# A change to a kernel

A Trainium2 kernel in raw Bass. Each change is traced through the code before it is run; then its result is given, and at the end why.

## The inputs

From the reference program:

~~~python
kernel_name = 'mk_xattn_seq_d2_seqx_r4_f3f353'
~~~

The reference program's inputs, by name, type and shape:

~~~text
x: float32 [8, 100, 512]
ctx_2048: float32 [8, 361, 512]
L0_xattn_w_q: float32 [512, 512]
L0_xattn_w_k: float32 [512, 512]
L0_xattn_w_v: float32 [512, 512]
L0_xattn_w_o: float32 [512, 512]
L0_xattn_alpha: float32 []
L1_xattn_ln1_scale: float32 [512]
L1_xattn_ln1_offset: float32 [512]
L1_xattn_wq1: float32 [512, 2048]
L1_xattn_bq1: float32 [2048]
L1_xattn_wk1: float32 [512, 2048]
L1_xattn_bk1: float32 [2048]
L1_xattn_wv1: float32 [512, 2048]
L1_xattn_bv1: float32 [2048]
L1_xattn_wo1: float32 [2048, 512]
L1_xattn_bo1: float32 [512]
L1_xattn_bias_k1: float32 [1, 1, 16, 128]
L1_xattn_bias_v1: float32 [1, 1, 16, 128]
L1_xattn_ln2_scale: float32 [512]
L1_xattn_ln2_offset: float32 [512]
L1_xattn_wq2: float32 [512, 2048]
L1_xattn_bq2: float32 [2048]
L1_xattn_wk2: float32 [512, 2048]
L1_xattn_bk2: float32 [2048]
L1_xattn_wv2: float32 [512, 2048]
L1_xattn_bv2: float32 [2048]
L1_xattn_wo2: float32 [2048, 512]
L1_xattn_bo2: float32 [512]
L1_xattn_bias_k2: float32 [1, 1, 16, 128]
L1_xattn_bias_v2: float32 [1, 1, 16, 128]
L1_xattn_ln_mlp_scale: float32 [512]
L1_xattn_ln_mlp_offset: float32 [512]
L1_xattn_w_fc1: float32 [512, 2048]
L1_xattn_b_fc1: float32 [2048]
L1_xattn_w_fc2: float32 [2048, 512]
L1_xattn_b_fc2: float32 [512]
~~~

## The kernel

This version passes the check below. Parts that the changes do not touch are left out, as marked.

~~~python
from contextlib import ExitStack
import numpy as np
import concourse.bass as bass
from concourse import mybir
F32 = mybir.dt.float32
F32R = mybir.dt.float32r
ACT = mybir.ActivationFunctionType
ALU = mybir.AluOpType
AX_X = mybir.AxisListType.X
P = 128
B, L, D = 8, 100, 512
S = 361
T = S + 1
H = 16
DC = D // P
HALVES = 2
TURNS = HALVES
NB = B // HALVES
N = NB * L
NQ = N // 2
CH = 121
CHUNKS = [(0, CH), (CH, CH), (2 * CH, T - 2 * CH)]
LAYERS = 2
PAIRS = H // 2
STEPS = 2 * NB
FB = 16
QUADS = FB // 4
EPS = 1e-5
HEAD_SCALE = float(P) ** -0.5
FULL_SCALE = float(D) ** -0.5
BQ, BK, BV, BIAS_K = range(4)
Y_BANKS = (3, 4, 5, 6, 7, 3, 4, 5)
WQ, WK, WV, WO = range(4)
SCALE_COL, OFFSET_COL, RES_COL = range(3)
def build(nc, xT_d, ctxT_d, ctx_d, l0w_d, alpha_d, pair_w_d, cols_d, rows_d, norm_d, mlp_w_d, mlp_b_d, out_d):
    with ExitStack() as ctx:
        def sb(name, shape, dt=F32, stack=ctx):
            return stack.enter_context(nc.sbuf_tensor(name, shape, dt))
        def split(name, shape, stack=ctx):
            return sb(name + "_hi", shape, F32R, stack), sb(name + "_lo", shape, F32R, stack)
        def sem(name):
            return ctx.enter_context(nc.semaphore(name))
# ... lines 43 to 106 left out
        psum = ctx.enter_context(nc.psum_tensor("psum", [P, 8, 512], F32))
        bank = [psum[:, j, :] for j in range(8)]
        K_BANK, S_BANK, PT_BANK = 0, 1, 2
        U_BANK = 3
        Q_BANKS = (7, 5)
        O_BANKS, LAST_O_BANKS = (6, 7), (0, 7)
        def u_banks(a, first):
            return psum[:, U_BANK + 2 * a:U_BANK + 2 * a + 2, first * 2 * L:(first + 1) * 2 * L]\
                .rearrange("p m (u q) -> p m u q", q=L)
        def sems(names):
            return [sem(n) for n in names.split()]
# ... lines 118 to 136 left out
        s_mm, s_max, s_neg, s_exp, s_rcp, s_norm = sems("s_mm s_max s_neg s_exp s_rcp s_norm")
        pt_mm, pt_hi_s, pt_lo_s, pb_s, u_mm, u_side_s, u_sum, u_hi_s, u_lo_s = sems(
            "pt_mm pt_hi_s pt_lo_s pb_s u_mm u_side_s u_sum u_hi_s u_lo_s")
        o_mm, o_hi_s, o_lo_s, y_mm, y_add = sems("o_mm o_hi_s o_lo_s y_mm y_add")
        mstage_ld = [sem(f"mstage_ld{j}") for j in range(4)]
        w1_hi_s, w2_hi_s, w1_ready, w2_ready, mlp_b_ready = sems("w1_hi_s w2_hi_s w1_ready w2_ready mlp_b_ready")
        g_mm, g_gelu, g_hi_s, g_lo_s, m_mm, m_add = sems("g_mm g_gelu g_hi_s g_lo_s m_mm m_add")
        landed = sem("landed")
        def wait(eng, s, base, local, first):
            if first and local <= 0:
                return
            eng.wait_ge(s, base + local)
        def chunk(ap, c):
            return ap[:, c * P:(c + 1) * P]
        def piece(n):
            return slice(n * NQ, (n + 1) * NQ)
        def added(half, l):
            return half * (LAYERS * PAIRS * 8) + l * (PAIRS * 8) + TURNS * DC
        def batch(b):
            return slice(b * L, (b + 1) * L)
        def ends_apart(eng, count, body):
            body(0, True, False)
            with eng.Fori(1, count - 1) as index:
                body(index, False, False)
            body(count - 1, False, True)
        def x_is(half, blocks):
            return half * (LAYERS + 1) + (blocks + 1)
        def ctx_parts(half):
            return half * NB + TURNS * NB
        def steps_before(sb_, i, first):
            return (sb_, i, first) if i >= 0 else (sb_ - STEPS, i + STEPS, False)
        block = ctx.enter_context(nc.Block())
        @block.sync
        def _(sp):
            def load_ctx(turn, b, done):
                if done is not None:
                    sp.wait_ge(ct_lo_s, done)
                sp.dma_start(ct_stage[:, :, :], ctxT_d[turn * NB + b]).then_inc(ct_ld, 16)
                if done is not None:
                    sp.wait_ge(cr_lo_s, done)
                rows = ctx_d[turn * NB + b]
                sp.dma_start(cr_stage[1:CH, 0, :], rows[0:CH - 1, :]).then_inc(cr_ld, 16)
                sp.dma_start(cr_stage[0:CH, 1, :], rows[CH - 1:2 * CH - 1, :]).then_inc(cr_ld, 16)
                sp.dma_start(cr_stage[0:CH - 1, 2, :], rows[2 * CH - 1:S, :]).then_inc(cr_ld, 16)
            sp.dma_start(xT[:, :, :], xT_d[0]).then_inc(x_ld[0], 16)
            sp.wait_ge(cr_clear, 1)
            load_ctx(0, 0, None)
            sp.dma_start(alpha_col[:, :], alpha_d.partition_broadcast(P)).then_inc(alpha_ld, 16)
            sp.dma_start(cols[:, :, :], cols_d).then_inc(cols_ld, 16)
# ... lines 186 to 190 left out
            for b in range(NB):
                load_ctx(1, b, NB + b)
            sp.wait_ge(y_add, DC)
            sp.dma_start(out_d[1], xT[:, :, :]).then_inc(landed, 16)
            def load(slot, w, pair_row):
                sp.dma_start(stage[slot][:, :, :],
                             pair_w_d[bass.ds(pair_row * 4 + w, 1)].rearrange("o p u n -> (o p) u n"))\
                  .then_inc(stage_ld[slot], 16)
# ... lines 199 to 209 left out
                    def load_wo(pair):
                        sp.wait_ge(wv_done, (pg + pair) * 2 + 2)
                        load(0, WO, l * PAIRS + pair)
                    def load_pair(pair, first, last):
                        if not first:
                            load_wo(pair - 1)
                        sp.wait_ge(wk_done, (pg + pair) * 2 + 2)
                        load(1, WQ, l * PAIRS + (pair + 1))
                        sp.wait_ge(wq_done, (pg + pair) * 2 + 4)
                        load(1, WK, l * PAIRS + (pair + 1))
                        wait(sp, wo_done, (pg + pair) * 2, 0, first)
                        load(0, WV, l * PAIRS + pair)
                        if not first:
                            sp.wait_ge(dv_lo_s, pg + pair)
                        sp.dma_start(vb_rows[:, :, :], rows_d[bass.ds(l * PAIRS + pair, 1)]).then_inc(vb_ld, 16)
# ... lines 225 to 228 left out
                def ctx_again(b):
                    load_ctx(0, b, half * NB + (TURNS * NB + b))
# ... lines 231 to 257 left out
        def _(pool):
            def copy(out, in_):
                return nc.gpsimd.tensor_tensor(out, in_, zero_col[0:in_.shape[0], :].broadcast_to(tuple(in_.shape)), ALU.add)
# ... lines 261 to 268 left out
            def ctx_rows_lo(b, done):
                pool.wait_ge(cr_hi_s, done + 1)
                nc.gpsimd.tensor_tensor(r_lo[0:CH, 3 * b:3 * b + 3, :], cr_stage[0:CH, :, :],
                                        r_hi[0:CH, 3 * b:3 * b + 3, :].bitcast(F32), ALU.subtract).then_inc(cr_lo_s, 1)
            def split_one(hi, lo, slot, u, hi_s, done, pairs_before):
                copy(hi, stage[slot][:, u, :]).then_inc(hi_s, 1)
                pool.wait_ge(hi_s, pairs_before * 2 + (u + 1))
                nc.gpsimd.tensor_tensor(lo, stage[slot][:, u, :], hi.bitcast(F32), ALU.subtract).then_inc(done, 1)
# ... lines 277 to 285 left out
            with pool.Fori(0, HALVES) as half:
                with pool.Fori(0, LAYERS) as l:
# ... lines 288 to 290 left out
                    def split_wq(pair, first):
                        pool.wait_ge(stage_ld[1], (pg + pair) * 32 + 16)
                        for u in range(2):
                            wait(pool, q_mm, (pg + pair) * 2, u - 1, first)
                            split_one(wq_hi[:, u, :], wq_lo[:, u, :], 1, u, wq_hi_s, wq_done, pg + pair)
                    def split_wk(pair, first):
                        pool.wait_ge(stage_ld[1], (pg + pair) * 32 + 32)
                        for u in range(2):
                            wait(pool, k_mm, (pg + pair) * STEPS, u - 1, first)
                            split_one(wk_hi[:, u, :], wk_lo[:, u, :], 1, u, wk_hi_s, wk_done, pg + pair)
                    def split_wv(pair, first):
                        pool.wait_ge(stage_ld[0], (pg + pair) * 32 + 16)
                        for u in range(2):
                            wait(pool, o_mm, (pg + pair) * 2, u - 1, first)
                            split_one(wv_hi[:, u, :], wv_lo[:, u, :], 0, u, wv_hi_s, wv_done, pg + pair)
                    def split_wo(pair, u, first):
                        if u == 0:
                            pool.wait_ge(stage_ld[0], (pg + pair) * 32 + 32)
                        wait(pool, y_mm, (pg + pair) * 8, 4 * u, first)
                        split_one(wo_hi[:, :], wo_lo[:, :], 0, u, wo_hi_s, wo_done, pg + pair)
                    def split_last_wo():
                        end = pg + PAIRS
                        pool.wait_ge(s_mm, end * STEPS)
                        split_one(last_wo_hi, last_wo_lo, 0, 1, wo_hi_s, wo_done, end - 1)
                    def split_pair(pair, first, last):
                        if not first:
                            split_wo(pair - 1, 0, isinstance(pair, int) and pair == 1)
                        split_wq(pair + 1, False)
                        if not first:
                            split_wo(pair - 1, 1, False)
                        if last:
                            split_wv(pair, first)
                        split_wk(pair + 1, False)
                        if not last:
                            split_wv(pair, first)
                    split_pair(0, True, False)
                    split_pair(1, False, False)
                    with pool.Fori(2, PAIRS - 1) as pair:
                        split_pair(pair, False, False)
                    split_pair(PAIRS - 1, False, True)
                    split_wo(PAIRS - 1, 0, False)
                    split_last_wo()
                pool.wait_ge(x_ready, x_is(half, LAYERS))
                def w1_low(fb, k):
                    pool.wait_ge(w1_hi_s, fb + (k + 1))
                    nc.gpsimd.tensor_tensor(w1_lo[:, k % 2, :], mlp_stage[k % 4][:, 0, :],
                                            w1_hi[:, k % 2, :].bitcast(F32), ALU.subtract).then_inc(w1_ready, 1)
                def w2_low(fb, k):
                    pool.wait_ge(w2_hi_s, fb + (k + 1))
                    nc.gpsimd.tensor_tensor(w2_lo[:, k % 2, :], mlp_stage[k % 4][:, 1, :],
                                            w2_hi[:, k % 2, :].bitcast(F32), ALU.subtract).then_inc(w2_ready, 1)
                def split_mlp(quad, first, last):
                    fb = half * FB + quad * 4
                    for u in range(4):
                        if not (last and u >= 2):
                            w1_low(fb, u + 2)
                        if not (last and u == 3):
                            w2_low(fb, u + 1)
                        if first and u == 1 or last and u == 0:
                            b = 2 if last else 1
                            ctx_rows_lo(b, half * NB + (TURNS * NB + b))
                w1_low(half * FB, 0)
# ... lines 353 to 358 left out
        def _(pe):
            def mm3(out, w_hi, w_lo, x_hi, x_lo, start=True, stop=True):
                pe.matmul(out, w_hi, x_hi, start=start, stop=False)
                pe.matmul(out, w_hi, x_lo, start=False, stop=False)
                return pe.matmul(out, w_lo, x_hi, start=False, stop=stop)
            def product(out, w_hi, w_lo, x_hi, x_lo):
                for c in range(DC):
                    mm = mm3(out, w_hi(c), w_lo(c), x_hi(c), x_lo(c), start=(c == 0), stop=(c == DC - 1))
                return mm
            def single_head():
# ... lines 369 to 376 left out
                def scores0(turn, b):
                    pe.wait_ge(ct_lo_s, turn * NB + b + 1)
                    ctx_b = slice(b * T, (b + 1) * T)
                    product(bank[4 + b % 2][0:L, 0:T], lambda c: q2_hi[:, c, batch(b)], lambda c: q2_lo[:, c, batch(b)],
                            lambda c: c_hi[:, c, ctx_b], lambda c: c_lo[:, c, ctx_b]).then_inc(ls_mm, 1)
                def turned(turn, b):
                    done = turn * NB + b
                    pe.wait_ge(lu_copied, done + 1)
                    if b >= 1:
                        pe.wait_ge(lu_lo, done)
                    for m in range(DC):
                        mm = pe.transpose(bank[0][:, m * L:(m + 1) * L], chunk(u_rows[0:L, :], m), ident[0:L, 0:L])
                    mm.then_inc(lt_mm, 1)
                for turn in range(TURNS):
                    xs_hi, xs_lo = ((h_hi, h_lo), (x1_hi, x1_lo))[turn]
                    pe.wait_ge(x_lo_s, turn + 1)
                    if turn == 0:
                        pe.wait_ge(lw_lo, DC)
                    else:
                        pe.wait_ge(y_add, DC)
                    for m in range(DC):
                        product(bank[m][:, 0:N], lambda c: chunk(qk_hi[:, c, :], m), lambda c: chunk(qk_lo[:, c, :], m),
# ... lines 399 to 425 left out
                    for m in range(DC):
                        product(bank[m][:, 0:N], lambda c: chunk(vo_hi[:, c, :], m), lambda c: chunk(vo_lo[:, c, :], m),
                                lambda c: h_hi[:, c, :], lambda c: h_lo[:, c, :]).then_inc(ld_mm, 1)
            def norm_sums(k2, between=None):
                for n in range(2):
                    for c in range(DC):
                        mm = pe.matmul(bank[5 + n][:, 0:NQ], mean_w[:, :], xT[:, c, piece(n)], start=(c == 0),
                                       stop=(c == DC - 1))
                    mm.then_inc(n_mean, 1)
                if between is not None:
                    between()
                for n in range(2):
                    pe.wait_ge(n_sq, k2 + n + 1)
                    for c in range(DC):
                        mm = pe.matmul(bank[3 + n][:, 0:NQ], mean_w[:, :], sq[:, n, c, :], start=(c == 0),
                                       stop=(c == DC - 1))
                    mm.then_inc(n_var, 1)
            def layer(half, l):
                ph = half * LAYERS + l
                pe.wait_ge(x_ready, x_is(half, 0) + l)
                def keys(pair, i, first):
                    pg = ph * PAIRS + pair
                    b, u = divmod(i, 2)
                    ctx_b = slice(b * T, (b + 1) * T)
                    if b == 0:
                        pe.wait_ge(wk_done, pg * 2 + (u + 1))
                    wait(pe, k_lo_s, pg * STEPS, i, first)
                    product(bank[K_BANK][:, 0:T], lambda c: chunk(wk_hi[:, u, :], c), lambda c: chunk(wk_lo[:, u, :], c),
                            lambda c: c_hi[:, c, ctx_b], lambda c: c_lo[:, c, ctx_b]).then_inc(k_mm, 1)
                pe.wait_ge(ct_lo_s, ctx_parts(half) - 1)
                norm_sums(half * 6 + l * 2, lambda: keys(0, 0, True))
                keys(0, 1, True)
                pe.wait_ge(n_lo, half * 6 + l * 2 + 2)
                pe.wait_ge(ct_lo_s, ctx_parts(half))
                pe.wait_ge(cr_lo_s, ctx_parts(half))
                def queries(pair2, u):
                    pe.wait_ge(wq_done, pair2 + (u + 1))
                    product(bank[Q_BANKS[u]][:, 0:N], lambda c: chunk(wq_hi[:, u, :], c), lambda c: chunk(wq_lo[:, u, :], c),
                            lambda c: h_hi[:, c, :], lambda c: h_lo[:, c, :]).then_inc(q_mm, 1)
                def prob_rows(st, i, first):
                    pe.wait_ge(s_norm, st + (i + 1))
                    wait(pe, pt_lo_s, st, i, first)
                    for t, (t0, rows) in enumerate(CHUNKS):
                        mm = pe.transpose(bank[PT_BANK][0:rows, t * L:(t + 1) * L], prob[0:L, t0:t0 + rows],
                                          ident[0:L, 0:L])
                    mm.then_inc(pt_mm, 1)
                def attend(st, b, first, added_before=None):
                    pe.wait_ge(pt_lo_s, st + (2 * b + 2))
                    if added_before is not None:
                        pe.wait_ge(y_add, added_before)
                    for m in range(DC):
                        if m % 2 == 0:
                            wait(pe, u_lo_s, st, 2 * b - 1 + m // 2, first)
                        both, low = bank[U_BANK + m][:, 0:4 * L], bank[U_BANK + m][:, 0:2 * L]
                        for t, (_, rows) in enumerate(CHUNKS):
                            w_hi, w_lo = (chunk(part[0:rows, 3 * b + t, :], m) for part in (r_hi, r_lo))
                            if t == 2:
                                pe.matmul(low, w_lo, pT_hi[0:rows, t, :, :], start=False, stop=False)
                            mm = pe.matmul(both, w_hi, pT[0:rows, :, t, :, :], start=(t == 0), stop=(t == 2))
                            if t < 2:
                                pe.matmul(low, w_lo, pT_hi[0:rows, t, :, :], start=False, stop=False)
                        if m % 2 == 1:
                            mm.then_inc(u_mm, 1)
                def outputs_part(pg, u, b0, b1, banks=O_BANKS):
                    columns = slice(b0 * L, b1 * L)
                    out = bank[banks[u]][:, columns]
                    pe.wait_ge(u_lo_s, pg * STEPS - (STEPS - 2 * b1))
                    pe.wait_ge(dv_lo_s, pg)
                    pe.wait_ge(pb_s, pg * NB - (NB - b1))
                    pe.wait_ge(wv_done, pg * 2 - 1 + u)
                    for c in range(DC):
                        mm3(out, chunk(wv_hi[:, u, :], c), chunk(wv_lo[:, u, :], c), u_hi[:, c, u, columns],
                            u_lo[:, c, u, columns], start=(c == 0), stop=False)
                    mm = pe.matmul(out, dv3[:, u * P:(u + 1) * P], pb3[:, u, columns], start=False, stop=True)
                    if b1 == NB:
                        mm.then_inc(o_mm, 1)
                def project(pg, ya, u, st=None, wo=(wo_hi, wo_lo)):
                    pe.wait_ge(o_lo_s, pg * 2 - 1 + u)
                    pe.wait_ge(wo_done, pg * 2 - 1 + u)
                    for m in range(DC):
                        y = u * DC + m
                        if st is not None and y != 4:
                            pe.wait_ge(u_lo_s, st + {0: 1, 1: 1, 2: 2, 3: 2, 5: 3, 6: 3, 7: 4}[y])
                        before = {5: 0, 6: 1, 7: 2}.get(y)
                        if before is not None:
                            pe.wait_ge(y_add, ya + (before + 1))
                        mm3(bank[Y_BANKS[y]][:, 0:N], chunk(wo[0], m), chunk(wo[1], m), o_hi[:, u, :], o_lo[:, u, :])\
                            .then_inc(y_mm, 1)
                def pair_steps(pair, first, last):
                    pg = ph * PAIRS + pair
                    st = pg * STEPS
                    ya = added(half, l) + (pair - 1) * 8
                    for i in range(STEPS):
                        if not (first and i < 2):
                            keys(pair, i, first)
                        if i == 0:
                            if not first:
                                attend((pg - 1) * STEPS, 2, False, ya)
                            queries(pg * 2, 0)
                        if i == 1:
                            if not first:
                                pe.wait_ge(u_lo_s, (pg - 1) * STEPS + 6)
                            queries(pg * 2, 1)
                        if i == 2 and not first:
                            pe.wait_ge(q_lo_s, pg * 2 + 2)
                            attend((pg - 1) * STEPS, 3, False)
                        if i == 3 and not first:
                            for head in range(2):
                                outputs_part(pg, head, 0, NB)
                        if i == 4 or i == 6:
                            if i == 4 and not first:
                                pe.wait_ge(o_lo_s, pg * 2 - 1)
                            attend(st, i // 2 - 2, first, ya + 4 if i == 6 and not first else None)
                        if i == 5 and not first:
                            project(pg, ya, 0, st)
                        if i == 7 and not first:
                            project(pg, ya, 1, st)
                        if not first or i >= 2:
                            prob_rows(*steps_before(st, i - 2, first))
                        if i >= 1:
                            scores_at(pg, i - 1, first)
                        elif not first:
                            scores_at(pg - 1, STEPS - 1, False)
                def scores_at(pg, i, first):
                    b, u = divmod(i, 2)
                    pe.wait_ge(k_lo_s, pg * STEPS + (i + 1))
                    if b == 0:
                        pe.wait_ge(kcol_lo, pg * 2 + (u + 1))
                        pe.wait_ge(q_lo_s, pg * 2 + (u + 1))
                    wait(pe, s_exp, pg * STEPS, i, first)
                    mm3(bank[S_BANK][0:L, 0:T], q_hi[:, u, batch(b)], q_lo[:, u, batch(b)],
                        k_hi[:, u, :], k_lo[:, u, :]).then_inc(s_mm, 1)
                ends_apart(pe, PAIRS, pair_steps)
                end = ph * PAIRS + (PAIRS - 1)
                ya = added(half, l) + (PAIRS - 1) * 8
                attend(end * STEPS, 2, False, ya)
                prob_rows(end * STEPS, STEPS - 2, False)
                scores_at(end, STEPS - 1, False)
                for u in range(2):
                    outputs_part(end + 1, u, 0, NB - 1, LAST_O_BANKS)
                prob_rows(end * STEPS, STEPS - 1, False)
                attend(end * STEPS, 3, False)
                for u in range(2):
                    outputs_part(end + 1, u, NB - 1, NB, LAST_O_BANKS)
                project(end + 1, ya, 0)
                project(end + 1, ya, 1, None, (last_wo_hi, last_wo_lo))
            def mlp_block(half):
                pe.wait_ge(x_ready, x_is(half, LAYERS))
                norm_sums(half * 6 + 4)
                pe.wait_ge(n_lo, half * 6 + 6)
                def hidden(fb, u, first):
                    pe.wait_ge(w1_ready, fb + (u + 1))
                    wait(pe, g_gelu, fb, u - 1, first)
                    product(bank[u % 2][:, 0:N], lambda c: chunk(w1_hi[:, u % 2, :], c),
                            lambda c: chunk(w1_lo[:, u % 2, :], c), lambda c: h_hi[:, c, :], lambda c: h_lo[:, c, :])\
                        .then_inc(g_mm, 1)
                def mlp_steps(quad, first, last):
                    fb = half * FB + quad * 4
                    for u in range(4):
                        if not (last and u == 3):
                            hidden(fb, u + 1, first)
                        pe.wait_ge(w2_ready, fb + (u + 1))
                        pe.wait_ge(g_lo_s, fb + (u + 1))
                        for m in range(DC):
                            wait(pe, m_add, fb * DC, (u - 1) * DC + m + 1, first)
                            mm3(bank[2 + m][:, 0:N], chunk(w2_hi[:, u % 2, :], m), chunk(w2_lo[:, u % 2, :], m),
                                g_hi[:, u % 2, :], g_lo[:, u % 2, :]).then_inc(m_mm, 1)
                hidden(half * FB, 0, True)
                ends_apart(pe, QUADS, mlp_steps)
            single_head()
# ... lines 596 to 600 left out
        def _(act):
            def copy(out, in_):
                return nc.scalar.activation(out, in_, ACT.Copy)
            def split_ctx_hi(b, done):
                act.wait_ge(ct_ld, done * 16 + 16)
                copy(c_hi[:, :, b * T + 1:(b + 1) * T], ct_stage[:, :, :]).then_inc(ct_hi_s, 1)
                act.wait_ge(cr_ld, done * 48 + 48)
                copy(r_hi[0:CH, 3 * b:3 * b + 3, :], cr_stage[0:CH, :, :]).then_inc(cr_hi_s, 1)
            def single_head():
# ... lines 610 to 613 left out
                def weights_hi(j):
                    for g in range(j * DC, j * DC + DC):
                        act.wait_ge(lw_mm, g + 1)
                        copy((qk_hi, vo_hi)[j][:, g % DC, :], bank[g]).then_inc(lw_hi, 1)
                def queries_hi(turn):
                    for m in range(DC):
                        act.wait_ge(lq_mm, turn * DC + m + 1)
                        copy(q2_hi[:, m, :], bank[m][:, 0:N]).then_inc(lq_hi, 1)
                def exp0(turn, b):
                    act.wait_ge(ls_neg, turn * NB + b + 1)
                    st = stats[0:L, b % 2, :]
                    nc.scalar.activation(prob0[0:L, 1:T], bank[4 + b % 2][0:L, 1:T], ACT.Exp, bias=st[:, 1:2],
                                         scale=FULL_SCALE, accum_out=st[:, 2:3]).then_inc(ls_exp, 1)
                def turned_hi(turn, b):
                    act.wait_ge(lt_mm, turn * NB + b + 1)
                    copy(h_hi[:, :, batch(b)], bank[0][:, 0:DC * L].rearrange("p (m q) -> p m q", q=L)).then_inc(lu_hi, 1)
# ... lines 630 to 650 left out
                def beside_first(b):
                    if b == 0:
                        split_ctx_hi(3, 3)
                    if b == 2:
                        split_ctx_hi(0, 4)
# ... lines 656 to 660 left out
                queries_hi(1)
                batches(1, lambda b: split_ctx_hi(3, 7) if b == 0 else None)
            def load_table(function):
                nc.scalar.activation(unused[:, :], eps_col[:, :], function)
# ... lines 665 to 682 left out
            def layer(half, l):
                ph = half * LAYERS + l
                def keys_hi(pair, i, first):
                    pg = ph * PAIRS + pair
                    st = pg * STEPS
                    u = i % 2
                    act.wait_ge(k_mm, st + (i + 1))
                    if i == 0:
                        act.wait_ge(bk_ready, pg + 1)
                    wait(act, s_mm, st, i - 1, first)
                    nc.scalar.activation(k_hi[:, u, 1:T], bank[K_BANK][:, 1:T], ACT.Identity,
                                         bias=bk_c[:, u:u + 1]).then_inc(k_hi_s, 1)
                norm_act(half * 6 + l * 2, lambda: keys_hi(0, 0, True), lambda: None, ACT.Exp)
                act.wait_ge(n_lo, half * 6 + l * 2 + 2)
                act.wait_ge(landed, half * (DC * 16) + 16)
                def exps(st, i, first):
                    act.wait_ge(s_neg, st + (i + 1))
                    wait(act, pt_mm, st, i, first)
                    stat = stats[0:L, i % 2, :]
                    nc.scalar.activation(prob[0:L, :], bank[S_BANK][0:L, 0:T], ACT.Exp, bias=stat[:, 1:2],
                                         scale=HEAD_SCALE, accum_out=stat[:, 2:3]).then_inc(s_exp, 1)
                def prob_hi(pg, i, first):
                    b, u = divmod(i, 2)
                    act.wait_ge(pt_mm, pg * STEPS + (i + 1))
                    if u == 0:
                        wait(act, pb_s, pg * NB, b, first)
                    copy(pT_hi[0:CH, :, u, :], bank[PT_BANK][0:CH, 0:3 * L].rearrange("p (t q) -> p t q", q=L))\
                        .then_inc(pt_hi_s, 1)
                def attended_hi(st, b):
                    def high(a):
                        act.wait_ge(u_sum, st + (2 * b + a + 1))
                        copy(u_hi[:, 2 * a:2 * a + 2, :, batch(b)], u_banks(a, 0)).then_inc(u_hi_s, 1)
                    for a in range(2):
                        act.wait_ge(u_mm, st + (2 * b + a + 1))
                        if a == 1:
                            act.wait_ge(u_sum, st + (2 * b + 1))
                        copy(u_side[:, :, :, :], u_banks(a, 1)).then_inc(u_side_s, 1)
                        if a == 1:
                            high(0)
                    high(1)
                def outputs_hi(pg, u, banks=O_BANKS):
                    act.wait_ge(o_mm, pg * 2 - 1 + u)
                    if u == 0:
                        act.wait_ge(bv_ready, pg)
                    nc.scalar.activation(o_hi[:, u, :], bank[banks[u]][:, 0:N], ACT.Identity,
                                         bias=bv_c[:, u:u + 1]).then_inc(o_hi_s, 1)
                def q_hi_of(pg, u):
                    act.wait_ge(q_mm, pg * 2 + (u + 1))
                    if u == 0:
                        act.wait_ge(bq_ready, pg + 1)
                    nc.scalar.activation(q_hi[:, u, :], bank[Q_BANKS[u]][:, 0:N], ACT.Identity,
                                         bias=bq_c[:, u:u + 1]).then_inc(q_hi_s, 1)
# ... lines 735 to 770 left out
            def mlp_block(half):
                def w1_high(quad, k, first):
                    act.wait_ge(mstage_ld[k % 4], half * (QUADS * 16) + (quad + k // 4) * 16 + 16)
                    wait(act, g_mm, half * FB + quad * 4, k - 1, first)
                    copy(w1_hi[:, k % 2, :], mlp_stage[k % 4][:, 0, :]).then_inc(w1_hi_s, 1)
                def w2_high(quad, k, first):
                    act.wait_ge(mstage_ld[k % 4], half * (QUADS * 16) + (quad + k // 4) * 16 + 16)
                    wait(act, m_mm, (half * FB + quad * 4) * DC, (k - 1) * DC, first)
                    copy(w2_hi[:, k % 2, :], mlp_stage[k % 4][:, 1, :]).then_inc(w2_hi_s, 1)
                norm_act(half * 6 + 4, lambda: None, lambda: w1_high(0, 0, True), ACT.Gelu)
                w2_high(0, 0, True)
                w1_high(0, 1, True)
                act.wait_ge(n_lo, half * 6 + 6)
                def mlp_act(quad, first, last):
                    fb = half * FB + quad * 4
                    for u in range(4):
                        act.wait_ge(g_mm, fb + (u + 1))
                        act.wait_ge(mlp_b_ready, fb + (u + 1))
                        wait(act, g_lo_s, fb, u - 1, first)
                        nc.scalar.activation(gelu[:, u % 2, :], bank[u % 2][:, 0:N], ACT.Gelu,
                                             bias=mlp_b_c[:, u % 2:u % 2 + 1])\
                          .then_inc(g_gelu, 1)
                        act.wait_ge(g_gelu, fb + (u + 1))
                        wait(act, m_mm, fb * DC, DC * (u - 1), first)
                        copy(g_hi[:, u % 2, :], gelu[:, u % 2, :]).then_inc(g_hi_s, 1)
                        if not (last and u >= 2):
                            w1_high(quad, u + 2, first)
                        if not (last and u == 3):
                            w2_high(quad, u + 1, first)
                        if first and u == 1 or last and u == 0:
                            b = 2 if last else 1
                            split_ctx_hi(b, half * NB + (TURNS * NB + b))
                split_ctx_hi(0, half * NB + TURNS * NB)
                ends_apart(act, QUADS, mlp_act)
                split_ctx_hi(3, half * NB + (TURNS * NB + 3))
# ... lines 806 to 812 left out
        def _(dve):
            sub = ALU.subtract
            def low(out, value, hi):
                return nc.vector.tensor_tensor(out, value, hi.bitcast(F32), sub)
            def low_biased(out, value, bias, hi):
                return nc.vector.scalar_tensor_tensor(out=out, in0=value, scalar=bias, in1=hi.bitcast(F32), op0=ALU.add,
                                                      op1=sub)
            def block_done():
                nc.vector.memset(flag[:, :], 0.0).then_inc(x_ready, 1)
            def maxima(st, scores, scale, mm, max_s, neg_s, count):
                dve.wait_ge(mm, count)
                nc.vector.reduce_max(st[:, 0:1], scores, AX_X).then_inc(max_s, 1)
                dve.wait_ge(max_s, count)
                nc.vector.tensor_scalar(st[:, 1:2], st[:, 0:1], -scale, None, ALU.mult).then_inc(neg_s, 1)
            def normalise(st, p, exp_s, rcp_s, norm_s, count):
                dve.wait_ge(exp_s, count)
                nc.vector.reciprocal(st[:, 3:4], st[:, 2:3]).then_inc(rcp_s, 1)
                dve.wait_ge(rcp_s, count)
                nc.vector.tensor_scalar(p, p, st[:, 3:4], None, ALU.mult).then_inc(norm_s, 1)
            def split_ctx_lo(b, done):
                dve.wait_ge(ct_hi_s, done + 1)
                ctx_b = slice(b * T + 1, (b + 1) * T)
                low(c_lo[:, :, ctx_b], ct_stage[:, :, :], c_hi[:, :, ctx_b]).then_inc(ct_lo_s, 1)
            def single_head():
                nc.vector.memset(cr_stage[:, :, :], 0.0).then_inc(cr_clear, 1)
                def weights_lo(j):
                    for g in range(j * DC, j * DC + DC):
                        dve.wait_ge(lw_hi, g + 1)
                        low((qk_lo, vo_lo)[j][:, g % DC, :], bank[g], (qk_hi, vo_hi)[j][:, g % DC, :]).then_inc(lw_lo, 1)
                def queries_lo(turn):
                    for m in range(DC):
                        dve.wait_ge(lq_hi, turn * DC + m + 1)
                        low(q2_lo[:, m, :], bank[m][:, 0:N], q2_hi[:, m, :]).then_inc(lq_lo, 1)
                def softmax0(turn, b):
                    st = stats[0:L, b % 2, :]
                    count = turn * NB + b + 1
                    maxima(st, bank[4 + b % 2][0:L, 1:T], FULL_SCALE, ls_mm, ls_max, ls_neg, count)
                    normalise(st, prob0[0:L, 1:T], ls_exp, ls_rcp, ls_norm, count)
                def turned_lo(turn, b):
                    dve.wait_ge(lu_hi, turn * NB + b + 1)
                    low(h_lo[:, :, batch(b)], bank[0][:, 0:DC * L].rearrange("p (m q) -> p m q", q=L),
                        h_hi[:, :, batch(b)]).then_inc(lu_lo, 1)
                def batches(turn, between):
                    softmax0(turn, 0)
                    for b in range(NB):
                        dve.wait_ge(lp_hi, turn * NB + b + 1)
                        low(p0_lo[0:CH, :, :].rearrange("p t q -> p (t q)"), bank[6][0:CH, 0:3 * L],
                            p0_hi[0:CH, :, :].rearrange("p t q -> p (t q)")).then_inc(lp_lo, 1)
                        if b + 1 < NB:
                            softmax0(turn, b + 1)
                        if b >= 1:
                            turned_lo(turn, b - 1)
                        between(b)
                    turned_lo(turn, NB - 1)
                def residual(turn, x):
                    for m in range(DC):
                        dve.wait_ge(ld_mm, turn * DC + m + 1)
                        nc.vector.scalar_tensor_tensor(out=xT[:, m, :], in0=bank[m][:, 0:N], scalar=alpha_col[:, 0:1],
                                                       in1=x[:, m, :], op0=ALU.mult, op1=ALU.add).then_inc(y_add, 1)
                dve.wait_ge(x_hi_s, 1)
                low(h_lo[:, :, :], xT[:, :, :], h_hi[:, :, :]).then_inc(x_lo_s, 1)
# ... lines 874 to 880 left out
                def beside_first(b):
                    if b == 0:
                        split_ctx_lo(3, 3)
                    if b == 2:
                        split_ctx_lo(0, 4)
# ... lines 886 to 892 left out
                queries_lo(1)
                batches(1, lambda b: split_ctx_lo(3, 7) if b == 0 else None)
                dve.wait_ge(landed, 16)
                residual(1, x1)
                dve.wait_ge(y_add, TURNS * DC)
                block_done()
            def norm_dve(k2, norms, between):
# ... lines 900 to 904 left out
                for n in range(2):
                    dve.wait_ge(n_sq, k2 + n + 1)
                    for c in range(DC):
                        f = nc.vector.tensor_scalar(cen[:, n, c, :], cen[:, n, c, :],
                                                    norm_p[:, c, SCALE_COL:SCALE_COL + 1], None, ALU.mult)
                    f.then_inc(n_by_scale, 1)
                between()
# ... lines 912 to 924 left out
                for c in range(DC):
                    r = nc.vector.tensor_scalar(xT[:, c, :], xT[:, c, :], norm_p[:, c, RES_COL:RES_COL + 1], None,
                                                ALU.add)
                r.then_inc(n_res, 1)
            def layer(half, l):
                ph = half * LAYERS + l
                def column(out, kind, pair, ready, n=2, u=0):
                    src = cols[:, kind, bass.ds(l * H + (pair * 2 + u), n)]
                    return nc.vector.tensor_scalar(out, src, 0.0, None, ALU.add).then_inc(ready, 1)
                def keys_lo(pair, i):
                    pg = ph * PAIRS + pair
                    u = i % 2
                    dve.wait_ge(k_hi_s, pg * STEPS + (i + 1))
                    low_biased(k_lo[:, u, 1:T], bank[K_BANK][:, 1:T], bk_c[:, u:u + 1], k_hi[:, u, 1:T])\
                        .then_inc(k_lo_s, 1)
                    if i < 2:
                        column(k_hi[:, u, 0:1], BIAS_K, pair, kcol_hi, 1, u)
                        dve.wait_ge(kcol_hi, pg * 2 + (u + 1))
                        low(k_lo[:, u, 0:1], cols[:, BIAS_K, bass.ds(l * H + (pair * 2 + u), 1)], k_hi[:, u, 0:1])\
                            .then_inc(kcol_lo, 1)
                def queries_lo(pg, u):
                    dve.wait_ge(q_hi_s, pg * 2 + (u + 1))
                    low_biased(q_lo[:, u, :], bank[Q_BANKS[u]][:, 0:N], bq_c[:, u:u + 1], q_hi[:, u, :]).then_inc(q_lo_s, 1)
                def bias_rows(pairs_done):
                    dve.wait_ge(vb_ld, pairs_done * 16)
                    nc.vector.tensor_tensor(dv[:, :], vb_rows[:, 1, :], vb_rows[:, 0, :], sub).then_inc(dv_s, 1)
                    dve.wait_ge(dv_s, pairs_done)
                    nc.vector.tensor_copy(dv3[0:1, :], dv[:, :])
                    nc.vector.tensor_copy(dv3[32:33, :], dv[:, :]).then_inc(dv_hi_s, 1)
                    dve.wait_ge(dv_hi_s, pairs_done)
                    low(dv3[64:65, :], dv[:, :], dv3[0:1, :]).then_inc(dv_lo_s, 1)
                def softmax(st, i):
                    maxima(stats[0:L, i % 2, :], bank[S_BANK][0:L, 0:T], HEAD_SCALE, s_mm, s_max, s_neg, st + (i + 1))
                    normalise(stats[0:L, i % 2, :], prob[0:L, :], s_exp, s_rcp, s_norm, st + (i + 1))
                def prob_lo(pg, i):
                    b, u = divmod(i, 2)
                    dve.wait_ge(pt_hi_s, pg * STEPS + (i + 1))
                    low(pT_lo[0:CH, :, u, :], bank[PT_BANK][0:CH, 0:3 * L].rearrange("p (t q) -> p t q", q=L),
                        pT_hi[0:CH, :, u, :]).then_inc(pt_lo_s, 1)
                    if u == 1:
                        dve.wait_ge(pt_lo_s, pg * STEPS + (i + 1))
                        for row, part in ((0, pT_hi), (32, pT_lo), (64, pT_hi)):
                            kept = nc.vector.tensor_copy(pb3[row:row + 1, :, batch(b)], part[0:1, 0, :, :].bitcast(F32))
                        kept.then_inc(pb_s, 1)
                def attended_lo(st, b):
                    for a in range(2):
                        dve.wait_ge(u_side_s, st + (2 * b + a + 1))
                        nc.vector.tensor_tensor(u_banks(a, 0), u_banks(a, 0), u_side[:, :, :, :], ALU.add)\
                            .then_inc(u_sum, 1)
                    for a in range(2):
                        dve.wait_ge(u_hi_s, st + (2 * b + a + 1))
                        low(u_lo[:, 2 * a:2 * a + 2, :, batch(b)], u_banks(a, 0), u_hi[:, 2 * a:2 * a + 2, :, batch(b)])\
                            .then_inc(u_lo_s, 1)
                def outputs_lo(pg, u, banks=O_BANKS):
                    dve.wait_ge(o_hi_s, pg * 2 - 1 + u)
                    low_biased(o_lo[:, u, :], bank[banks[u]][:, 0:N], bv_c[:, u:u + 1], o_hi[:, u, :]).then_inc(o_lo_s, 1)
                def add_pieces(pg, u, ya=None):
                    for m in range(DC):
                        y = u * DC + m
                        if ya is not None:
                            dve.wait_ge(y_add, ya + (m + 1))
                        dve.wait_ge(y_mm, pg * 8 + (y - 7))
                        nc.vector.tensor_tensor(xT[:, m, :], bank[Y_BANKS[y]][:, 0:N], xT[:, m, :], ALU.add)\
                          .then_inc(y_add, 1)
                def pair_steps(pair, first, last):
                    pg = ph * PAIRS + pair
                    st = pg * STEPS
                    for i in range(STEPS):
                        u = i % 2
                        if not (first and i == 0):
                            keys_lo(pair, i)
                        if i == 7 and not last:
                            dve.wait_ge(k_lo_s, st + STEPS)
                            column(bk_c[:, :], BK, pair + 1, bk_ready)
                        if i == 0:
                            if not first:
                                attended_lo((pg - 1) * STEPS, 2)
                            dve.wait_ge(bq_ready, pg + 1)
                            queries_lo(pg, 0)
                        if i == 1:
                            queries_lo(pg, 1)
                        if i == 2:
                            if not last:
                                dve.wait_ge(q_lo_s, pg * 2 + 2)
                                column(bq_c[:, :], BQ, pair + 1, bq_ready)
                            if not first:
                                column(bv_c[:, :], BV, pair - 1, bv_ready)
                                bias_rows(pg)
                                attended_lo((pg - 1) * STEPS, 3)
                        if i == 3 and not first:
                            dve.wait_ge(bv_ready, pg)
                            outputs_lo(pg, 0)
                        if i == 4 or i == 6:
                            attended_lo(st, i // 2 - 2)
                        if i == 5 and not first:
                            add_pieces(pg, 0)
                            outputs_lo(pg, 1)
                        if i == 7 and not first:
                            add_pieces(pg, 1)
                        if i >= 2:
                            prob_lo(pg, i - 2)
                        elif not first:
                            prob_lo(pg - 1, STEPS + i - 2)
                        if i >= 1:
                            softmax(st, i - 1)
                        elif not first:
                            softmax((pg - 1) * STEPS, STEPS - 1)
                        if i == 7 and last:
                            column(bv_c[:, :], BV, pair, bv_ready)
                            bias_rows(pg + 1)
                def first_keys():
                    dve.wait_ge(bk_ready, ph * PAIRS + 1)
                    keys_lo(0, 0)
                column(bq_c[:, :], BQ, 0, bq_ready)
                column(bk_c[:, :], BK, 0, bk_ready)
                norm_dve(half * 6 + l * 2, half * 3 + l, first_keys)
                dve.wait_ge(landed, half * (DC * 16) + 16)
                ends_apart(dve, PAIRS, pair_steps)
                end = ph * PAIRS + (PAIRS - 1)
                attended_lo(end * STEPS, 2)
                prob_lo(end, STEPS - 2)
                softmax(end * STEPS, STEPS - 1)
                prob_lo(end, STEPS - 1)
                attended_lo(end * STEPS, 3)
                dve.wait_ge(bv_ready, end + 1)
                outputs_lo(end + 1, 0, LAST_O_BANKS)
                outputs_lo(end + 1, 1, LAST_O_BANKS)
                add_pieces(end + 1, 0)
                add_pieces(end + 1, 1, added(half, l) + (PAIRS - 1) * 8)
                dve.wait_ge(y_add, added(half, l) + PAIRS * 8)
                block_done()
            def mlp_block(half):
                nc.vector.memset(cr_stage[:, :, :], 0.0).then_inc(cr_clear, 1)
                norm_dve(half * 6 + 4, half * 3 + 2, lambda: None)
                def bias(f, u):
                    nc.vector.tensor_scalar(mlp_b_c[:, u % 2:u % 2 + 1], mlp_b[:, bass.ds(f, 1)], 0.0, None, ALU.add)\
                      .then_inc(mlp_b_ready, 1)
                def gate_lo(fb, u):
                    dve.wait_ge(g_hi_s, fb + (u + 1))
                    low(g_lo[:, u % 2, :], gelu[:, u % 2, :], g_hi[:, u % 2, :]).then_inc(g_lo_s, 1)
                def mlp_dve(quad, first, last):
                    fb = half * FB + quad * 4
                    for u in range(4):
                        if not (last and u >= 2):
                            bias(quad * 4 + (u + 2), u)
                        if not (last and u == 3):
                            gate_lo(fb, u + 1)
                        if last and u == 3:
                            split_ctx_lo(3, half * NB + (TURNS * NB + 3))
                            dve.wait_ge(xn_ld, half * 16 + 16)
                        for m in range(DC):
                            dve.wait_ge(m_mm, fb * DC + (u * DC + m + 1))
                            nc.vector.tensor_tensor((y_out if last and u == 3 else xT)[:, m, :], bank[2 + m][:, 0:N],
                                                    xT[:, m, :], ALU.add).then_inc(m_add, 1)
                        if first and u == 1 or last and u == 0:
                            b = 2 if last else 1
                            split_ctx_lo(b, half * NB + (TURNS * NB + b))
                bias(0, 0)
                bias(1, 1)
                split_ctx_lo(0, half * NB + TURNS * NB)
                gate_lo(half * FB, 0)
                ends_apart(dve, QUADS, mlp_dve)
                dve.wait_ge(m_add, half * (FB * DC) + FB * DC)
                nc.vector.tensor_copy(xT[:, :, :], x_next[:, :, :]).then_inc(x_ready, 1)
            nc.vector.memset(mean_w[:, :], 1.0 / D).then_inc(const_ready, 1)
# ... lines 1090 to 1099 left out
def kernel(**inputs):
# ... lines 1101 to 1104 left out
    def rows(m):
        return np.moveaxis(m.reshape(m.shape[:-2] + (m.shape[-2] // P, P, m.shape[-1])), -3, -2)
    def head_cols(m):
        return rows(np.moveaxis(m.reshape(D, H, P), 1, 0)).reshape(H, P, D)
    def both(name):
        return np.stack([a[f"L1_xattn_{name}1"], a[f"L1_xattn_{name}2"]])
    def layer_w(i):
        w = {n: a[f"L1_xattn_{n}{i}"] for n in ("wq", "wk", "wv", "wo")}
        m = np.stack([head_cols(w["wq"]), head_cols(w["wk"]), head_cols(w["wv"]), w["wo"].reshape(H, P, D)])
        return m.reshape(4, PAIRS, 2, P, D).transpose(1, 0, 3, 2, 4)
    def norm_cols(*names):
        return np.stack([a[f"L1_xattn_{n}"].reshape(DC, P).T for n in names], 2)
# ... lines 1117 to 1136 left out
    for name, arr in arrays.items():
        feed[f"{name}_dram"] = np.ascontiguousarray(arr)
        args.append(nc.dram_tensor(f"{name}_dram", arr.shape, _mybir.dt.from_np(arr.dtype), kind="ExternalInput").ap())
    out = nc.dram_tensor("out_dram", (HALVES, P, DC, N), F32, kind="ExternalOutput").ap()
# ... lines 1141 to 1144 left out
~~~

## The check

Each version is built for the chip and then run in the instruction-level simulator with its race detector on. The run must end, and the outputs must be finite and agree with the reference within bounds. A version can fail by a data race, a semaphore race, a deadlock, NaN or inf, wrong values, a read of memory that it has not written, or a refusal by the build. The simulator fills memory that was never written with NaN and refuses most reads of bytes that still belong to an earlier tile.

## Change 1, to the kernel above

~~~diff
--- before.py
+++ after.py
@@ -469,13 +469,15 @@
                         mm = pe.transpose(bank[PT_BANK][0:rows, t * L:(t + 1) * L], prob[0:L, t0:t0 + rows],
                                           ident[0:L, 0:L])
                     mm.then_inc(pt_mm, 1)
-                def attend(st, b, first, added_before=None):
+                def attend(st, b, first, added_before=None, bank_by_bank=False):
                     pe.wait_ge(pt_lo_s, st + (2 * b + 2))
-                    if added_before is not None:
+                    if added_before is not None and not bank_by_bank:
                         pe.wait_ge(y_add, added_before)
                     for m in range(DC):
                         if m % 2 == 0:
                             wait(pe, u_lo_s, st, 2 * b - 1 + m // 2, first)
+                        if added_before is not None and bank_by_bank:
+                            pe.wait_ge(y_add, added_before + (m + 1))
                         both, low = bank[U_BANK + m][:, 0:4 * L], bank[U_BANK + m][:, 0:2 * L]
                         for t, (_, rows) in enumerate(CHUNKS):
                             w_hi, w_lo = (chunk(part[0:rows, 3 * b + t, :], m) for part in (r_hi, r_lo))
@@ -489,11 +491,12 @@
                 def outputs_part(pg, u, b0, b1, banks=O_BANKS):
                     columns = slice(b0 * L, b1 * L)
                     out = bank[banks[u]][:, columns]
-                    pe.wait_ge(u_lo_s, pg * STEPS - (STEPS - 2 * b1))
                     pe.wait_ge(dv_lo_s, pg)
                     pe.wait_ge(pb_s, pg * NB - (NB - b1))
                     pe.wait_ge(wv_done, pg * 2 - 1 + u)
                     for c in range(DC):
+                        if u == 0 and c % 2 == 0:
+                            pe.wait_ge(u_lo_s, pg * STEPS - (STEPS - 2 * b1) - 1 + c // 2)
                         mm3(out, chunk(wv_hi[:, u, :], c), chunk(wv_lo[:, u, :], c), u_hi[:, c, u, columns],
                             u_lo[:, c, u, columns], start=(c == 0), stop=False)
                     mm = pe.matmul(out, dv3[:, u * P:(u + 1) * P], pb3[:, u, columns], start=False, stop=True)
@@ -535,7 +538,7 @@
                         if i == 4 or i == 6:
                             if i == 4 and not first:
                                 pe.wait_ge(o_lo_s, pg * 2 - 1)
-                            attend(st, i // 2 - 2, first, ya + 4 if i == 6 and not first else None)
+                            attend(st, i // 2 - 2, first, ya if i == 6 and not first else None, True)
                         if i == 5 and not first:
                             project(pg, ya, 0, st)
                         if i == 7 and not first:
@@ -978,8 +981,8 @@
                 def outputs_lo(pg, u, banks=O_BANKS):
                     dve.wait_ge(o_hi_s, pg * 2 - 1 + u)
                     low_biased(o_lo[:, u, :], bank[banks[u]][:, 0:N], bv_c[:, u:u + 1], o_hi[:, u, :]).then_inc(o_lo_s, 1)
-                def add_pieces(pg, u, ya=None):
-                    for m in range(DC):
+                def add_pieces(pg, u, pieces, ya=None):
+                    for m in pieces:
                         y = u * DC + m
                         if ya is not None:
                             dve.wait_ge(y_add, ya + (m + 1))
@@ -1017,14 +1020,18 @@
                         if i == 4 or i == 6:
                             attended_lo(st, i // 2 - 2)
                         if i == 5 and not first:
-                            add_pieces(pg, 0)
-                            outputs_lo(pg, 1)
+                            add_pieces(pg, 0, (0, 1))
                         if i == 7 and not first:
-                            add_pieces(pg, 1)
+                            add_pieces(pg, 1, (0, 1))
                         if i >= 2:
                             prob_lo(pg, i - 2)
                         elif not first:
                             prob_lo(pg - 1, STEPS + i - 2)
+                        if i == 5 and not first:
+                            add_pieces(pg, 0, (2, 3))
+                            outputs_lo(pg, 1)
+                        if i == 7 and not first:
+                            add_pieces(pg, 1, (2, 3))
                         if i >= 1:
                             softmax(st, i - 1)
                         elif not first:
@@ -1049,8 +1056,8 @@
                 dve.wait_ge(bv_ready, end + 1)
                 outputs_lo(end + 1, 0, LAST_O_BANKS)
                 outputs_lo(end + 1, 1, LAST_O_BANKS)
-                add_pieces(end + 1, 0)
-                add_pieces(end + 1, 1, added(half, l) + (PAIRS - 1) * 8)
+                add_pieces(end + 1, 0, range(DC))
+                add_pieces(end + 1, 1, range(DC), added(half, l) + (PAIRS - 1) * 8)
                 dve.wait_ge(y_add, added(half, l) + PAIRS * 8)
                 block_done()
             def mlp_block(half):
~~~

### Trace

**Step 1. Hunks in order.**
- `attend`: new parameter `bank_by_bank`. The single wait on `y_add` becomes one per m, for banks 3 to 6.
- `outputs_part`: the wait on `u_lo_s` before the loop goes. A wait inside the c loop comes for u == 0 and even c. It touches `u_hi`, `u_lo` and the output bank (6/7, or 0/7 at the tail).
- `pair_steps` (PE): the i == 6 attend gets `ya` and True. At i == 4, None and True.
- `add_pieces`: takes a list of pieces.
- `pair_steps` (DVE): at i = 5 and 7 the pieces are split around `prob_lo`. `outputs_lo(pg, 1)` moves behind `prob_lo`.
- Tail: both calls pass `range(DC)`.

**Step 2. Per-bank waits in `attend`.** Do the counts match the banks? `project(pg, ya, 0, st)` writes y = 0..3 to banks 3, 4, 5, 6. DVE adds them in order, giving `y_add` = ya+1..ya+4. The i == 6 attend writes bank 3+m after ya+m+1. For pair 1, `ya` = added(half, l), so m = 0 waits +1 and m = 3 waits +4. Each bank's reader has finished before its writer starts, and DVE reading bank 4 while PE writes bank 3 uses different banks. The wait on `u_lo_s`, st+1 for m = 0 and st+2 for m = 2, stays in front. At i == 4 `added_before` is None, so no wait is issued. The i == 0 attend keeps its early wait by the default False. Counts agree.

**Step 3. DVE reordering, deadlock?** DVE at i = 5: `keys_lo(5)`, pieces 0 and 1, `prob_lo(3)`, pieces 2 and 3, `outputs_lo(pg, 1)`, `softmax(4)`. `prob_lo(3)` needs `pt_hi_s` st+4, hence PE's `prob_rows` for 3, which PE issues after `project` 0. That project waits on `o_lo_s` pg*2-1 and `u_lo_s` up to st+2. It has no `y_add` wait, since `before` names only 5, 6 and 7. `prob_rows` 3 waits `s_norm` st+4, from DVE i = 4. No cycle there. PE at i = 6 needs `pt_lo_s` st+4 and `y_add` up to ya+4, all from DVE i = 5.

At i = 7, pieces y = 4 and 5 need `y_mm`. PE's `project` 1 waits `o_lo_s` pg*2 (DVE i = 5), `u_lo_s` up to st+4 (DVE i = 6), and `y_add` ya+1..ya+3. `prob_lo(5)` follows from `prob_rows` 5, after the project. No cycle in the printed lines. ACT's order in `pair_steps` is left out and not judged.

**Step 4. `xT` read-modify-write on DVE.** Does y = 4 (m = 0) still see y = 0's sum? DVE waits for `y_mm` of y = 4. PE issues that after attend's m = 3 wait on ya+4, and PE matmuls complete in program order, so the earlier sums are complete. For the next pair's u = 0 pieces, the i == 0 attend waits for all eight previous adds. At the tail, `range(DC)` keeps the old trips and the explicit waits for u = 1. This closes with `pe.wait_ge(y_add, added_before + (m + 1))`.

**Step 5. `outputs_part`, the data operands.** For b1 = 4 the wait is pg*8 - 1 + c//2. Pair pg-1, batch 3, part a raises `u_lo_s` to (pg-1)*8 + 7 + a, which is pg*8-1 for a = 0 and pg*8 for a = 1. c = 0, 1 read `u_lo[:, 0:2]` and c = 2, 3 read `u_lo[:, 2:4]`, so the data are covered. `u_hi` is covered too, as DVE's low waits on `u_hi_s`. With b1 = 3 at the tail, the first wait is end*8+5, which is batch 2, a = 0: correct. u = 1 has no wait of its own but follows u = 0 on PE in both kinds of call.

**Step 6. `outputs_part`, the destination bank.** What else did the removed wait protect? In the pair loop `banks=O_BANKS`, so u = 0 writes `bank[6][:, 0:400]`. `attend` writes `bank[U_BANK + m]`, and m = 3 is also bank 6. `u_banks(1, 0)` is banks 5 and 6, columns 0:200. Its last readers are ACT's `high(1)`, `copy(u_hi[:, 2:4...], u_banks(1, 0))`, and DVE's `low(u_lo[:, 2:4...], u_banks(1, 0), ...)`.

Take pg = 1, i = 3. The batch 3 attend ran at PE i = 2. DVE's `attended_lo(0, 3)` sums both halves, then runs low for a = 0 (`u_lo_s` = 7), then low for a = 1 (`u_lo_s` = 8). The old code waited for 1*8 - 0 = 8 before the first matmul. The new c = 0 waits for 8 - 1 + 0 = 7. So `mm3(..., start=True)` into bank 6 is released when a = 0's low completes, while DVE's next low still has bank 6 to read. The wait for 8 arrives only at c = 2, after six matmuls into that bank.

**Step 7. Does another wait close it?** `dv_lo_s` pg comes from `bias_rows(pg)`, which DVE issues before `attended_lo(..., 3)`. `pb_s` pg*4 comes from `prob_lo(pg-1, 7)` at DVE i = 1. `wv_done` pg*2-1 is Pool's split, following `o_mm` and stage loads, with nothing after this batch's lows. `keys(3)` waits `k_lo_s` st+3, from `keys_lo(2)`, which DVE issues before the attended block. PE's i = 2 tail, `prob_rows` 0 and `scores_at` 1, waits for `s_norm` st+1, `pt_lo_s` of the previous pair, `k_lo_s` st+2, `kcol_lo` pg*2+2, `q_lo_s` pg*2+2 and `s_exp` st+1, all raised from work before `attended_lo(..., 3)`. None covers DVE's second low.

Since DVE is strict FIFO, the second low comes directly after the increment to pg*8-1. PE's write and DVE's read of bank 6 are unordered, in the same quadrants and columns. ACT's `high(1)` is unordered as well: `u_lo_s` = pg*8-1 needs only `u_hi_s` of a = 0. The Trainium skill's PSUM page says that engines must be kept apart by bank and quadrant, and that a colliding read returns wrong data.

**Step 8. Remaining uses.** u = 1 in bank 7 is outside banks 3 to 6. At the tail, `LAST_O_BANKS` is (0, 7), also outside them, so the earlier wait there is harmless. The fault belongs to the pair loop, pairs 1 to 7 of each layer. No new operand types or buffers appear, so build rules are not touched.

**Step 9. Forecast.** The reordered adds and per-bank attend waits hold. The relaxed wait in `outputs_part` guards only the operand, while bank 6 still holds the attended values of m = 3. The missing order exists on every schedule and is met first at pair 1, step 3. Wrong values could follow from the overwritten bank, but the unordered access comes first. A data race in PSUM bank 6 is expected.

Verdict before the run: it fails with a data race (chance of passing: 3 in 100).

### Result

The version failed with a data race.

~~~text
PsumBankConflict: PSUM bank conflict (core 0): PE WRITE(psum) and the earlier Activation READ(psum) both use PSUM bank 6, partitions 0-31, and nothing orders them: the earlier instruction is Activation instruction #144 and engine PE is only synchronized with Activation instructions through #143.
Prior Instruction I-3928 : ACT Activation wait:S[u_sum]>=R[Activation_tmp_3908] out=[dt.float32r@u_hi_set+1900:[[3200, 128], [400, 4], [1, 100]]] in=[dt.float32@psum_set+2560:[[4096, 128], [512, 2], [1, 200]], 0, 1, 0] func=ActivationFunctionType.Copy  update:S[u_hi_s]++1
Current Instruction I-2072 :  PE Matmult wait:S[u_lo_s]>=R[PE_tmp_1930] out=[dt.float32@psum_set+3072:[[4096, 128], [1, 400]]] in=[dt.float32r@u_hi_set:[[3200, 128], [1, 400]], dt.float32r@wv_hi_set:[[1024, 128], [1, 128]]] start_tensor_calc=True stop_tensor_calc=False tile_size=(128, 128) tile_position=(0, 0) 
~~~

## Trying a fix

Step 6 found it, and step 7 named this reader: I-3928 is ACT's `high(1)`, reading banks 5 and 6 from offset 2560; I-2072 is `outputs_part`'s c = 0 write at 3072, bank 6. Only ACT instructions through #143, not #144, are ordered. Under `O_BANKS`, the first write needs the full count.

~~~diff
--- before.py
+++ after.py
@@ -497,5 +497,6 @@
                     for c in range(DC):
                         if u == 0 and c % 2 == 0:
-                            pe.wait_ge(u_lo_s, pg * STEPS - (STEPS - 2 * b1) - 1 + c // 2)
+                            part = 1 if banks is O_BANKS else c // 2
+                            pe.wait_ge(u_lo_s, pg * STEPS - (STEPS - 2 * b1) - 1 + part)
                         mm3(out, chunk(wv_hi[:, u, :], c), chunk(wv_lo[:, u, :], c), u_hi[:, c, u, columns],
                             u_lo[:, c, u, columns], start=(c == 0), stop=False)
~~~

In the pair loop the first wait becomes pg*8, raised by the second low, which follows `high(1)`; both last readers of bank 6 are then finished. Its repeat at c = 2 is already met. The tail, in banks 0 and 7, keeps its split waits. Every wait was in the old order, so no cycle arises from it. The main risk is a second fault in the reordered DVE adds against left-out ACT lines, which the first hid. Chance of passing: 92 in 100.

The patched version passed the check.

The run bears out the forecast: no second fault showed, and the patched version was not run on a chip. The patch cures the fault: in the pair loop both lows now come before the first write to bank 6. It gives up the split wait there, and with it the overlap of the first six matmuls with the second low. The reordered adds, the bank-by-bank waits and the tail's split waits stay, though no run tested each alone.

## Why change 1 failed

Before the change, the wait in front of the c loop covered both the operands `u_hi`/`u_lo` and the output bank that `attend` had filled.

Rule: two engines must not use one PSUM bank and quadrant unordered; the check enforces it and the Trainium skill's PSUM page states it. By that page an overlap on a chip raises PSUM_COLLISION and spoils reads, and even without an overlap the matmul could overwrite unread values. The chip outcome was not run.

The trace in hindsight. The forecast was right. Steps 6 and 7 decided it, and they hold. Step 6 follows DVE's second low first; the message names the other reader, which step 7 also lists. The DVE pair was likely unordered too, but the message does not name it. Step 3 left ACT's order in `pair_steps` open. The patched version keeps the reordered adds and the bank-by-bank `attend` waits, so the simulator accepts both. It also keeps the earlier wait at the tail, so step 8's claim that this wait is harmless there agrees with the passing run.

To carry over. When a wait is split to follow the operand slices of an accumulation, check also what the old wait protected in the destination bank: each remaining read or write by another engine, in that bank and in the quadrants that the matmuls write, must be ordered before the first matmul that writes there, not only before the matmuls that read the slice it feeds.
